# A change to a kernel

A Trainium2 kernel in Tile for eight cores. Each change is traced through the code before it is run; then its result is given, and at the end why.

## The inputs

From the reference program:

~~~python
kernel_name = 'mk_conv_seq_d2_conv_nchw256_57440d'
~~~

The reference program's inputs, by name, type and shape, before any split over the cores:

~~~text
x: bfloat16 [4, 256, 64, 64]
L0_conv_q_weight: bfloat16 [32, 256]
L0_conv_k_weight: bfloat16 [32, 256]
L0_conv_v_weight: bfloat16 [256, 256]
L0_conv_gamma: bfloat16 [1]
L1_conv_wf: bfloat16 [32, 256]
L1_conv_bf: bfloat16 [32]
L1_conv_wg: bfloat16 [32, 256]
L1_conv_bg: bfloat16 [32]
L1_conv_wh: bfloat16 [32, 256]
L1_conv_bh: bfloat16 [32]
L1_conv_wv: bfloat16 [256, 32]
L1_conv_bv: bfloat16 [256]
L1_conv_gamma: bfloat16 [1]
~~~

## The kernel

This version passes the check below.

~~~python
import concourse.bass as bass
import concourse.tile as tile
from concourse import mybir
from concourse.masks import make_identity
from concourse.libnrt import (
    PhysicalAddress,
    get_dma_mask_from_physical,
    logical_to_physical_core_id,
)
F32 = mybir.dt.float32
BF16 = mybir.dt.bfloat16
F16 = mybir.dt.float16
AF = mybir.ActivationFunctionType
OP = mybir.AluOpType
AX = mybir.AxisListType
ET = mybir.EngineType
HALF = 2048
QC = 256
NCH = HALF // QC
MS = 4096.0
PIECE = 512
def input_shard_spec():
    return {"x": (("core_a", "core_b"), None, None, None)}
def kernel(tc, ins, outs):
    nc = tc.nc
    out = outs[0].rearrange("b (t p) h w -> p b t (h w)", p=128)
    x = ins["x"].rearrange("b (t p) h w -> p (b t) (h w)", p=128)
    import contextlib
    with contextlib.ExitStack() as es:
        const = es.enter_context(tc.sbuf_pool(name="const", bufs=1))
        work = es.enter_context(tc.sbuf_pool(name="work", bufs=2))
        ppool = es.enter_context(tc.sbuf_pool(name="pp", bufs=4))
        ps_s = es.enter_context(tc.psum_pool(name="ps_s", bufs=2))
        ps_a = es.enter_context(tc.psum_pool(name="ps_a", bufs=1))
        ps_m = es.enter_context(tc.psum_pool(name="ps_m", bufs=2))
        pid = nc.sync.partition_id()
        half = pid % 2
        xsb = const.tile([128, 2, 2 * HALF], BF16, name="xsb")
        qk_nat = const.tile([64, 256], BF16, name="qk_nat")
        fgh_nat = const.tile([96, 256], BF16, name="fgh_nat")
        wv_nat = const.tile([128, 2, 256], BF16, name="wv_nat")
        wv1_nat = const.tile([128, 2, 32], BF16, name="wv1_nat")
        nc.scalar.dma_start(out=qk_nat[0:32], in_=ins["L0_conv_q_weight"][:, :])
        nc.scalar.dma_start(out=qk_nat[32:64], in_=ins["L0_conv_k_weight"][:, :])
        nc.scalar.dma_start(
            out=wv_nat[:],
            in_=ins["L0_conv_v_weight"][:, :].rearrange("(t p) c -> p t c", p=128),
        )
        for i, w in enumerate(["wf", "wg", "wh"]):
            nc.scalar.dma_start(
                out=fgh_nat[32 * i : 32 * i + 32], in_=ins["L1_conv_" + w][:, :]
            )
        nc.scalar.dma_start(
            out=wv1_nat[:],
            in_=ins["L1_conv_wv"][:, :].rearrange("(t p) c -> p t c", p=128),
        )
        for h, off in ((0, half * HALF), (1, (1 - half) * HALF)):
            for j in range(2):
                nc.sync.dma_start(
                    out=xsb[:, :, h * HALF + j * 1024 : h * HALF + (j + 1) * 1024],
                    in_=x[:, :, bass.ds(off + j * 1024, 1024)],
                )
        gam0 = const.tile([128, 1], BF16, name="gam0")
        gam1 = const.tile([128, 1], BF16, name="gam1")
        nc.gpsimd.dma_start(
            out=gam0[:], in_=ins["L0_conv_gamma"][:].unsqueeze(0).to_broadcast([128, 1])
        )
        nc.gpsimd.dma_start(
            out=gam1[:], in_=ins["L1_conv_gamma"][:].unsqueeze(0).to_broadcast([128, 1])
        )
        bcol = const.tile([128, 4], BF16, name="bcol")
        nc.gpsimd.memset(bcol[:], 0.0)
        nc.gpsimd.dma_start(out=bcol[0:32, 0:1], in_=ins["L1_conv_bf"][:].unsqueeze(1))
        nc.gpsimd.dma_start(out=bcol[64:96, 0:1], in_=ins["L1_conv_bf"][:].unsqueeze(1))
        nc.gpsimd.dma_start(out=bcol[0:32, 1:2], in_=ins["L1_conv_bg"][:].unsqueeze(1))
        nc.gpsimd.dma_start(out=bcol[0:32, 2:3], in_=ins["L1_conv_bh"][:].unsqueeze(1))
        bv_row = const.tile([1, 256], BF16, name="bv_row")
        nc.gpsimd.dma_start(out=bv_row[:], in_=ins["L1_conv_bv"][:].unsqueeze(0))
        identb = const.tile([128, 128], BF16, name="identb")
        identh = const.tile([128, 128], F16, name="identh")
        make_identity(nc, identb[:])
        make_identity(nc, identh[:])
        gam = const.tile([128, 2], F32, name="gam")
        nc.vector.tensor_copy(gam[:, 0:1], gam0[:])
        nc.vector.tensor_copy(gam[:, 1:2], gam1[:])
        bias = const.tile([128, 3], F32, name="bias")
        nc.vector.tensor_copy(bias[:, 0:2], bcol[:, 0:2])
        nc.vector.memset(bias[:, 2:3], 0.0)
        nc.vector.memset(bias[32:33, 1:3], MS)
        nc.vector.memset(bias[96:97, 2:3], MS)
        bh = const.tile([32, 1], BF16, name="bh")
        nc.vector.tensor_copy(bh[:], bcol[0:32, 2:3])
        flag_i = const.tile([1, 1], mybir.dt.int32, name="flag_i")
        ident1 = const.tile([128, 128], F32, name="ident1")
        nc.vector.tensor_copy(ident1[:], identb[:])
        ones = const.tile([128, 1], BF16, name="ones")
        nc.vector.memset(ones[:], 1.0)
        wq = const.tile([128, 2, 128], BF16, name="wq")
        wk = const.tile([128, 2, 192], BF16, name="wk")
        wf = const.tile([128, 2, 128], BF16, name="wf")
        wg = const.tile([128, 2, 128], BF16, name="wg")
        wh = const.tile([128, 2, 32], BF16, name="wh")
        wvT = const.tile([128, 2, 256], BF16, name="wvT")
        wv1 = const.tile([33, 256], F16, name="wv1")
        wv1b = const.tile([32, 256], BF16, name="wv1b")
        qa = const.tile([128, HALF], F16, name="qa")
        ka = const.tile([128, HALF], F16, name="ka")
        sq = const.tile([128, 2, HALF], BF16, name="sq")
        va = const.tile([128, 32, 258], F16, name="va")
        fa = const.tile([128, HALF], F16, name="fa")
        ga = const.tile([128, HALF], F16, name="ga")
        ha = const.tile([128, 32, 34], F16, name="ha")
        y16 = const.tile([128, 2, HALF], F16, name="y16")
        mxall = const.tile([128, 16, 8], F32, name="mxall")
        mx0 = const.tile([128, 16, 8], F32, name="mx0")
        mcol = [const.tile([128, 2, 128], F16, name=f"mcol{i}") for i in range(2)]
        gbuf = const.tile([128, 4, 8, 2, PIECE], BF16, name="gbuf")
        for t in (wq, wk, wf, wg):
            nc.vector.memset(t[:], 0.0)
        nc.gpsimd.memset(va[:, :, 256:257], 1.0)
        for t in mcol:
            nc.gpsimd.memset(t[:], 0.0)
        nc.gpsimd.memset(ga[64:128, :], 0.0)
        nc.gpsimd.memset(ga[96:97, :], MS)
        nc.gpsimd.memset(ha[:, :, 32:34], 1.0)
        def clamp_copy(eng, dst, src):
            eng(dst, src)
        def wt_qk():
            pt = ps_m.tile([128, 2, 64], BF16, name="pt", tag="ms")
            for c in range(2):
                nc.tensor.transpose(
                    pt[:, c, :], qk_nat[:, c * 128 : c * 128 + 128], identb[0:64, 0:64]
                )
            nc.vector.tensor_copy(wq[:, :, 0:32], pt[:, :, 0:32])
            nc.vector.tensor_copy(wq[:, :, 64:96], pt[:, :, 0:32])
            nc.vector.tensor_copy(wk[:, :, 64:96], pt[:, :, 32:64])
        def wt_v():
            pt = ps_m.tile([128, 2, 256], BF16, name="pt", tag="ms")
            for c in range(2):
                for o in range(2):
                    nc.tensor.transpose(
                        pt[:, c, o * 128 : o * 128 + 128],
                        wv_nat[:, o, c * 128 : c * 128 + 128],
                        identb[:],
                    )
            nc.vector.tensor_copy(wvT[:], pt[:])
        def wt_l1():
            pt = ps_m.tile([128, 2, 96], BF16, name="pt", tag="ms")
            for c in range(2):
                nc.tensor.transpose(
                    pt[:, c, :], fgh_nat[:, c * 128 : c * 128 + 128], identb[0:96, 0:96]
                )
            nc.vector.tensor_copy(wf[:, :, 0:32], pt[:, :, 0:32])
            nc.vector.tensor_copy(wf[:, :, 64:96], pt[:, :, 0:32])
            nc.vector.tensor_copy(wg[:, :, 0:32], pt[:, :, 32:64])
            nc.vector.tensor_copy(wh[:], pt[:, :, 64:96])
            pt = ps_m.tile([32, 256], BF16, name="pt", tag="ms")
            for c in range(2):
                nc.tensor.transpose(pt[:, c * 128 : c * 128 + 128], wv1_nat[:, c, :], identb[:])
            nc.vector.tensor_copy(wv1[0:32, :], pt[:])
            nc.vector.tensor_copy(wv1b[:], pt[:])
            pb = ps_m.tile([1, 256], F32, name="pb", tag="ms")
            nc.tensor.matmul(pb[:], bh[:], wv1b[:], start=True, stop=True)
            nc.vector.tensor_tensor(wv1[32:33, :], pb[:], bv_row[:], OP.add)
        def proj_q(j):
            js = slice(j * 512, j * 512 + 512)
            pq = ps_s.tile([128, 512], F32, name="pq", tag="s")
            for c in range(2):
                nc.tensor.matmul(pq[:], wq[:, c, :], xsb[:, c, js], start=(c == 0), stop=(c == 1))
            nc.vector.tensor_copy(qa[:, js], pq[:])
            nc.vector.tensor_tensor(sq[:, 0, js], qa[:, js], qa[:, js], OP.mult)
        def proj_k(j):
            js = slice(j * 512, j * 512 + 512)
            pk = ps_s.tile([128, 512], F32, name="pk", tag="s")
            for h in range(2):
                for c in range(2):
                    nc.tensor.matmul(
                        pk[:],
                        wk[:, c, 64:192] if h == 0 else wk[:, c, 0:128],
                        xsb[:, c, h * HALF + j * 512 : h * HALF + j * 512 + 512],
                        start=(h == 0 and c == 0), stop=(h == 1 and c == 1),
                    )
            nc.scalar.activation(ka[:, js], pk[:], AF.Identity, bias=bias[:, 2:3])
            nc.vector.tensor_tensor(sq[:, 1, js], ka[:, js], ka[:, js], OP.mult)
        vorder = [t for j in range(16) for t in (j, 16 + j)]
        def proj_v(i):
            pv = ps_m.tile([128, 2, 256], F32, name="pv", tag="ms")
            t0, t1 = vorder[2 * i], vorder[2 * i + 1]
            for k, t in enumerate((t0, t1)):
                for c in range(2):
                    nc.tensor.matmul(
                        pv[:, k, :], xsb[:, c, t * 128 : t * 128 + 128], wvT[:, c, :],
                        start=(c == 0), stop=(c == 1),
                    )
            eng = nc.vector.tensor_copy if i % 2 else nc.scalar.copy
            eng(va[:, bass.ds(t0, 2, step=16), 0:256], pv[:])
        def norms1():
            pn = ps_a.tile([128, 2, 16], F32, name="pn", tag="acc0")
            pn2 = ps_a.tile([128, 16], F32, name="pn2", tag="acc1")
            for t in range(16):
                ts = slice(t * 128, t * 128 + 128)
                for dst, a, r in ((pn[:, 0], 0, 0), (pn[:, 1], 1, 0), (pn2[:], 1, 64)):
                    nc.tensor.matmul(
                        dst[:, t : t + 1], sq[r : r + 32, a, ts], ones[r : r + 32, :],
                        start=True, stop=True,
                    )
            nm = work.tile([128, 3], F32, name="nm")
            nc.vector.reduce_max(nm[:, 0:2], pn[:], axis=AX.X)
            nc.vector.reduce_max(nm[:, 2:3], pn2[:], axis=AX.X)
            nc.vector.tensor_tensor(nm[:, 1:2], nm[:, 1:2], nm[:, 2:3], OP.max)
            return nm
        def norms2(nm):
            pr = ps_a.tile([1, 2, 128], F32, name="prn", tag="acc1")
            for k in range(2):
                nc.tensor.transpose(pr[:, k, :], nm[:, k : k + 1], ident1[:])
            n2 = work.tile([1, 2], F32, name="n2")
            nc.vector.reduce_max(n2[:], pr[:], axis=AX.X)
            fl = work.tile([1, 1], F32, name="fl")
            nc.vector.tensor_tensor(fl[:], n2[:, 0:1], n2[:, 1:2], OP.mult)
            nc.vector.tensor_scalar(flag_i[:], fl[:], 3600.0, None, OP.is_gt)
        def max_half(qt, kt, mx, t, jk, r):
            pm = ps_m.tile([128, 512], F32, name="pm", tag="ms")
            nc.tensor.matmul(
                pm[:],
                qt[64 * r : 64 * r + 64, t * 128 : t * 128 + 128],
                kt[64 * r : 64 * r + 64, jk * 512 : jk * 512 + 512],
                start=True, stop=True,
            )
            nc.vector.reduce_max(mx[:, t, 2 * jk + r : 2 * jk + r + 1], pm[:], axis=AX.X)
        def max_rows(qt, mx, c):
            mc = mcol[c % 2]
            mm = work.tile([128, 2], F32, name="mm", tag="mm", bufs=2)
            nc.vector.reduce_max(mm[:], mx[:, 2 * c : 2 * c + 2, :], axis=AX.X)
            nc.vector.tensor_scalar(
                mc[:, :, bass.ds(32, 2, step=64)],
                mm[:].unsqueeze(2).to_broadcast([128, 2, 2]),
                -1.0 / MS, None, OP.mult,
            )
        def max_rows2(qt, c):
            mc = mcol[c % 2]
            pr = ps_m.tile([128, 2, 128], F16, name="pr", tag="ms")
            for t in range(2):
                nc.tensor.transpose(pr[:, t, :], mc[:, t, :], identh[:])
            for r in (32, 96):
                nc.vector.tensor_copy(
                    qt[r : r + 1, c * QC : c * QC + QC],
                    pr[r : r + 1, :, :].rearrange("p a b -> p (a b)"),
                )
        stiles, ptiles, accs = {}, {}, {}
        def S(L, c, j):
            qt, kt = ((qa, ka), (fa, ga))[L]
            s = ps_s.tile([128, 2, 2, QC], F32, name="s", tag="s")
            for jj in range(2):
                for r in range(2):
                    k0 = (2 * j + jj) * 128
                    nc.tensor.matmul(
                        s[:, r, jj, :],
                        kt[64 * r : 64 * r + 64, k0 : k0 + 128],
                        qt[64 * r : 64 * r + 64, c * QC : c * QC + QC],
                        start=True, stop=True,
                    )
            p = ppool.tile([128, 2, 2, QC], BF16, name="p", tag="p")
            nc.scalar.activation(p[:], s[:], AF.Exp)
            ptiles[L, c, j] = p
        def PV(L, c, j):
            vt, nv = ((va, 257), (ha, 33))[L]
            if j == 0 and L == 0:
                accs[L, c] = [
                    ps_a.tile([128, nv], F32, name=f"acc{t}", tag=f"acc{t}") for t in range(2)
                ]
            elif j == 0:
                both = ps_a.tile([128, 2, 64], F32, name="both", tag=f"acc{c % 2}")
                accs[L, c] = [both[:, t, 0:nv] for t in range(2)]
            acc, p = accs[L, c], ptiles.pop((L, c, j))
            for t in range(2):
                for r in range(2):
                    for jj in range(2):
                        nc.tensor.matmul(
                            acc[t][:],
                            p[:, r, jj, t * 128 : t * 128 + 128],
                            vt[:, 16 * r + 2 * j + jj, 0:nv],
                            start=(j == 0 and r == 0 and jj == 0 and (L == 0 or t == 0)),
                            stop=(j == 7 and r == 1 and jj == 1),
                            **({} if L == 0 else dict(skip_group_check=True)),
                        )
        def norm_out(L, c):
            acc = accs.pop((L, c))
            nv = (256, 33)[L]
            os = []
            for t in range(2):
                rc = work.tile([128, 1], F32, name="rc", tag="rc", bufs=4)
                nc.vector.reciprocal(rc[:], acc[t][:, 256 - 224 * L : 257 - 224 * L])
                o = work.tile([128, nv], F16, name=f"o{L}", tag=f"o{L}", bufs=4)
                nc.vector.tensor_scalar(
                    o[:], acc[t][:, 0:nv], rc[:], gam[:, L : L + 1], OP.mult, OP.mult
                )
                os.append(o)
            return os
        def y_part(c, os):
            cs = slice(c * QC, c * QC + QC)
            pT = ps_m.tile([128, 2, QC], F16, name="pT", tag="ms")
            for t in range(2):
                for h in range(2):
                    nc.tensor.transpose(
                        pT[:, h, t * 128 : t * 128 + 128],
                        os[t][:, h * 128 : h * 128 + 128], identh[:],
                    )
            nc.vector.tensor_tensor(y16[:, :, cs], pT[:], xsb[:, :, cs], OP.add)
        def fgh_part(c):
            cs = slice(c * QC, c * QC + QC)
            pf = ps_m.tile([128, 2, QC], F32, name="pf", tag="ms")
            for w, k in ((wf, 0), (wg, 1)):
                for h in range(2):
                    nc.tensor.matmul(
                        pf[:, k, :], w[:, h, :], y16[:, h, cs], start=(h == 0), stop=(h == 1)
                    )
            ph = ps_m.tile([128, 2, 32], F32, name="ph", tag="ms")
            for t in range(2):
                for h in range(2):
                    q0 = c * QC + t * 128
                    nc.tensor.matmul(
                        ph[:, t, :], y16[:, h, q0 : q0 + 128], wh[:, h, :],
                        start=(h == 0), stop=(h == 1),
                    )
            nc.vector.tensor_scalar(ga[0:64, cs], pf[0:64, 1, :], bias[0:64, 1:2], None, OP.add)
            nc.vector.tensor_scalar(fa[:, cs], pf[:, 0, :], bias[:, 0:1], None, OP.add)
            nc.vector.tensor_copy(ha[:, 2 * c : 2 * c + 2, 0:32], ph[:])
        order = es.enter_context(
            tc.manual_schedule(engines={ET.PE, ET.Activation, ET.DVE})
        )
        wt_qk()
        for j in (0, 1):
            proj_q(j)
            proj_k(j)
        wt_v()
        for j in (2, 3):
            proj_q(j)
            proj_k(j)
        for i in range(3):
            proj_v(i)
        nm = norms1()
        for i in range(3, 6):
            proj_v(i)
        norms2(nm)
        for i in range(6, 16):
            proj_v(i)
        wt_l1()
        unsafe = nc.values_load(flag_i[:])
        with tc.If(unsafe > 0):
            for c in range(NCH):
                for t in (2 * c, 2 * c + 1):
                    for jk in range(4):
                        for r in range(2):
                            max_half(qa, ka, mx0, t, jk, r)
                max_rows(qa, mx0, c)
                max_rows2(qa, c)
        with tc.collective(
            replica_groups=[list(range(8))], shared_outs=[ga[:], ha[:], gbuf[:]], sems=8
        ) as cc:
            xs, outsem = cc.sems[0:4], cc.sems[4:8]
            def exchange(i):
                gs = slice(i * 512, i * 512 + 512)
                for arm in tc.SwitchCoreId([ET.Pool], n=128):
                    me = arm.pa
                    to = PhysicalAddress.from_phys(me.phys ^ 1)
                    mask = get_dma_mask_from_physical(me.phys, me.phys ^ 1)
                    kw = dict(
                        remote_sem=xs[i], pid=to.pnc, routing_id=to.rid, dma_engine_mask=mask
                    )
                    cc.remote_dma(ga[64:96, gs], ga[0:32, gs], **kw)
                    cc.remote_dma(
                        ha[:, 16 + 4 * i : 20 + 4 * i, :].rearrange("p a b -> p (a b)"),
                        ha[:, 4 * i : 4 * i + 4, :].rearrange("p a b -> p (a b)"),
                        **kw,
                    )
                cc.wait_inc(xs[i], 32, acquire=[ga[64:96, gs], ha[:, 16 + 4 * i : 20 + 4 * i, :]])
            todo = []
            done = set()
            def more(step, tiles, groups):
                for t in tiles:
                    for g in groups:
                        todo.extend((step, t, g, r) for r in range(2))
            S(0, 0, 0)
            S(0, 0, 1)
            pend = None
            for c in range(NCH):
                for j in range(8):
                    PV(0, c, j)
                    if j + 2 < 8:
                        S(0, c, j + 2)
                    elif c + 1 < NCH:
                        S(0, c + 1, j - 6)
                    if pend is not None:
                        if j == 0:
                            y_part(c - 1, pend)
                        elif j == 1:
                            fgh_part(c - 1)
                            pend = None
                            g = c // 2
                            k = 8 * c + j
                            if c % 2 == 0:
                                exchange(g - 1)
                                more(k + 1, range(2 * c - 2, 2 * c), range(g - 1))
                                more(k + 4, range(2 * c), [g - 1])
                            else:
                                more(k + 1, range(2 * c - 2, 2 * c), range(g))
                    if j != 0 or c == 0:
                        for _ in range(2):
                            if todo and todo[0][0] <= 8 * c + j:
                                u = todo.pop(0)[1:]
                                done.add(u)
                                max_half(fa, ga, mxall, *u)
                pend = norm_out(0, c)
            y_part(NCH - 1, pend)
            fgh_part(NCH - 1)
            exchange(3)
            def left(c):
                return [
                    (t, k, r)
                    for k in range(4) for t in (2 * c, 2 * c + 1) for r in range(2)
                    if (t, k, r) not in done
                ]
            def x0_part(os):
                px = ps_m.tile([33, QC], F16, name="px", tag="ms")
                for t in range(2):
                    nc.tensor.transpose(px[:, t * 128 : t * 128 + 128], os[t][:], identh[:])
                x0 = work.tile([33, QC], F16, name="x0", tag="x0")
                nc.vector.tensor_copy(x0[:], px[:])
                return x0
            ots = {}
            def out_part(c, x0):
                i = c // 2
                if c % 2 == 0:
                    ots[i] = work.tile([128, 2, PIECE], BF16, name="ot", tag="ot", bufs=2)
                ot = ots[i]
                po = ps_m.tile([128, 2, QC], F32, name="po", tag="ms")
                for h in range(2):
                    nc.tensor.matmul(
                        po[:, h, :], wv1[:, h * 128 : h * 128 + 128], x0[:], start=True, stop=True
                    )
                o0 = (c % 2) * QC
                nc.vector.tensor_tensor(
                    ot[:, :, o0 : o0 + QC], po[:], y16[:, :, c * QC : c * QC + QC], OP.add
                )
                if c % 2 == 0:
                    return
                nc.sync.dma_start(out=out[:, 0, :, i * PIECE : i * PIECE + PIECE], in_=ot[:])
                for arm in tc.SwitchCoreId([ET.Pool, ET.SP], n=256):
                    lg, node = arm.logical, arm.node_id_4
                    root = logical_to_physical_core_id(lg - lg % 8, node)
                    if lg % 8 == 0:
                        inc = 0
                        for r in range(1, 8):
                            src = logical_to_physical_core_id(lg + r, node)
                            inc += get_dma_mask_from_physical(src, root).bit_count()
                        cc.wait_inc(outsem[i], inc, acquire=[gbuf[:, i]])
                        for r in range(1, 8):
                            n0 = (r % 2) * HALF + i * PIECE
                            nc.sync.dma_start(
                                out=out[:, r // 2, :, n0 : n0 + PIECE], in_=gbuf[:, i, r]
                            )
                    else:
                        to = PhysicalAddress.from_phys(root)
                        cc.remote_dma(
                            gbuf[:, i, lg % 8].rearrange("p a b -> p (a b)"),
                            ot[:].rearrange("p a b -> p (a b)"),
                            remote_sem=outsem[i],
                            pid=to.pnc, routing_id=to.rid,
                            dma_engine_mask=get_dma_mask_from_physical(arm.pa.phys, root),
                        )
            fill, fill_due = [], {}
            for c in range(NCH):
                fill += [lambda u=u: max_half(fa, ga, mxall, *u) for u in left(c)]
                fill.append(lambda c=c: max_rows(fa, mxall, c))
                fill.append(lambda c=c: max_rows2(fa, c))
                if c == 0:
                    for f in fill:
                        f()
                    fill = []
                else:
                    due = len(fill)
                    fill_due[c] = due
            S(1, 0, 0)
            S(1, 0, 1)
            pend = None
            x0 = None
            ndone = 0
            for c in range(NCH):
                for j in range(8):
                    k = 8 * c + j
                    if j + 2 < 8:
                        S(1, c, j + 2)
                    elif c + 1 < NCH:
                        S(1, c + 1, j - 6)
                    PV(1, c, j)
                    if pend is not None and j == 2:
                        x0 = x0_part(pend)
                    elif pend is not None and j == 4:
                        out_part(c - 1, x0)
                        pend = None
                    want = max(
                        [-(-n * (k + 1) // (8 * cc_ - 3)) for cc_, n in fill_due.items() if cc_ > c],
                        default=0,
                    )
                    while ndone < min(want, len(fill)):
                        fill[ndone]()
                        ndone += 1
                pend = norm_out(1, c)
            out_part(NCH - 1, x0_part(pend))
~~~

## The check

Each version is built for the chip and then run in the instruction-level simulator with its race detector on. The run must end, and the outputs must be finite and agree with the reference within bounds. A version can fail by a data race, a semaphore race, a deadlock, NaN or inf, wrong values, a read of memory that it has not written, or a refusal by the build. The simulator fills memory that was never written with NaN and refuses most reads of bytes that still belong to an earlier tile. Tile gives a tile its slot at its first write; tiles of one tag take their slots in the order in which the code first writes them, while other ready work may be reordered; a deadlock over slots is found when the kernel is built. The race detector takes semaphore waits and drains, with what follows from them, as order. Queue order serves between TensorE's matmuls and transposes, except in the row-tile case below; on another engine it does not order a compute instruction's write after an earlier compute instruction's read, whatever the distance. It also counts as data races, when nothing orders them, two engines on one PSUM bank and 32-partition quadrant, reads included; two matmuls from different row tiles of one tiling mode into one bank and quadrant; and two Pool instructions in which different Q7 cores both read or both write the same 16 partitions, the cores being counted from each operand's start partition. A wait on an engine's compute instruction covers its earlier compute instructions. Most reads of SBUF or PSUM bytes last written under another tensor's name are refused, padding included.

## Change 1, to the kernel above

~~~diff
--- before.py
+++ after.py
@@ -31,8 +31,13 @@
         work = es.enter_context(tc.sbuf_pool(name="work", bufs=2))
         ppool = es.enter_context(tc.sbuf_pool(name="pp", bufs=4))
         ps_s = es.enter_context(tc.psum_pool(name="ps_s", bufs=2))
-        ps_a = es.enter_context(tc.psum_pool(name="ps_a", bufs=1))
-        ps_m = es.enter_context(tc.psum_pool(name="ps_m", bufs=2))
+        ps_b = es.enter_context(tc.psum_pool(name="ps_b", bufs=1))
+        scratch = {"tags": [0, 1, 2, 3], "n": 0}
+        def bank(shape, dt, name, tag=None):
+            if tag is None:
+                tag = scratch["tags"][scratch["n"] % len(scratch["tags"])]
+                scratch["n"] += 1
+            return ps_b.tile(shape, dt, name=name, tag=f"b{tag}")
         pid = nc.sync.partition_id()
         half = pid % 2
         xsb = const.tile([128, 2, 2 * HALF], BF16, name="xsb")
@@ -126,7 +131,7 @@
         def clamp_copy(eng, dst, src):
             eng(dst, src)
         def wt_qk():
-            pt = ps_m.tile([128, 2, 64], BF16, name="pt", tag="ms")
+            pt = bank([128, 2, 64], BF16, "pt")
             for c in range(2):
                 nc.tensor.transpose(
                     pt[:, c, :], qk_nat[:, c * 128 : c * 128 + 128], identb[0:64, 0:64]
@@ -135,7 +140,7 @@
             nc.vector.tensor_copy(wq[:, :, 64:96], pt[:, :, 0:32])
             nc.vector.tensor_copy(wk[:, :, 64:96], pt[:, :, 32:64])
         def wt_v():
-            pt = ps_m.tile([128, 2, 256], BF16, name="pt", tag="ms")
+            pt = bank([128, 2, 256], BF16, "pt")
             for c in range(2):
                 for o in range(2):
                     nc.tensor.transpose(
@@ -145,7 +150,7 @@
                     )
             nc.vector.tensor_copy(wvT[:], pt[:])
         def wt_l1():
-            pt = ps_m.tile([128, 2, 96], BF16, name="pt", tag="ms")
+            pt = bank([128, 2, 96], BF16, "pt")
             for c in range(2):
                 nc.tensor.transpose(
                     pt[:, c, :], fgh_nat[:, c * 128 : c * 128 + 128], identb[0:96, 0:96]
@@ -154,12 +159,12 @@
             nc.vector.tensor_copy(wf[:, :, 64:96], pt[:, :, 0:32])
             nc.vector.tensor_copy(wg[:, :, 0:32], pt[:, :, 32:64])
             nc.vector.tensor_copy(wh[:], pt[:, :, 64:96])
-            pt = ps_m.tile([32, 256], BF16, name="pt", tag="ms")
+            pt = bank([32, 256], BF16, "pt")
             for c in range(2):
                 nc.tensor.transpose(pt[:, c * 128 : c * 128 + 128], wv1_nat[:, c, :], identb[:])
             nc.vector.tensor_copy(wv1[0:32, :], pt[:])
             nc.vector.tensor_copy(wv1b[:], pt[:])
-            pb = ps_m.tile([1, 256], F32, name="pb", tag="ms")
+            pb = bank([1, 256], F32, "pb")
             nc.tensor.matmul(pb[:], bh[:], wv1b[:], start=True, stop=True)
             nc.vector.tensor_tensor(wv1[32:33, :], pb[:], bv_row[:], OP.add)
         def proj_q(j):
@@ -184,7 +189,7 @@
             nc.vector.tensor_tensor(sq[:, 1, js], ka[:, js], ka[:, js], OP.mult)
         vorder = [t for j in range(16) for t in (j, 16 + j)]
         def proj_v(i):
-            pv = ps_m.tile([128, 2, 256], F32, name="pv", tag="ms")
+            pv = bank([128, 2, 256], F32, "pv")
             t0, t1 = vorder[2 * i], vorder[2 * i + 1]
             for k, t in enumerate((t0, t1)):
                 for c in range(2):
@@ -195,8 +200,8 @@
             eng = nc.vector.tensor_copy if i % 2 else nc.scalar.copy
             eng(va[:, bass.ds(t0, 2, step=16), 0:256], pv[:])
         def norms1():
-            pn = ps_a.tile([128, 2, 16], F32, name="pn", tag="acc0")
-            pn2 = ps_a.tile([128, 16], F32, name="pn2", tag="acc1")
+            pn = bank([128, 2, 16], F32, "pn")
+            pn2 = bank([128, 16], F32, "pn2")
             for t in range(16):
                 ts = slice(t * 128, t * 128 + 128)
                 for dst, a, r in ((pn[:, 0], 0, 0), (pn[:, 1], 1, 0), (pn2[:], 1, 64)):
@@ -210,7 +215,7 @@
             nc.vector.tensor_tensor(nm[:, 1:2], nm[:, 1:2], nm[:, 2:3], OP.max)
             return nm
         def norms2(nm):
-            pr = ps_a.tile([1, 2, 128], F32, name="prn", tag="acc1")
+            pr = bank([1, 2, 128], F32, "prn")
             for k in range(2):
                 nc.tensor.transpose(pr[:, k, :], nm[:, k : k + 1], ident1[:])
             n2 = work.tile([1, 2], F32, name="n2")
@@ -219,7 +224,7 @@
             nc.vector.tensor_tensor(fl[:], n2[:, 0:1], n2[:, 1:2], OP.mult)
             nc.vector.tensor_scalar(flag_i[:], fl[:], 3600.0, None, OP.is_gt)
         def max_half(qt, kt, mx, t, jk, r):
-            pm = ps_m.tile([128, 512], F32, name="pm", tag="ms")
+            pm = bank([128, 512], F32, "pm")
             nc.tensor.matmul(
                 pm[:],
                 qt[64 * r : 64 * r + 64, t * 128 : t * 128 + 128],
@@ -236,9 +241,9 @@
                 mm[:].unsqueeze(2).to_broadcast([128, 2, 2]),
                 -1.0 / MS, None, OP.mult,
             )
-        def max_rows2(qt, c):
+        def max_rows2(qt, c, tag=None):
             mc = mcol[c % 2]
-            pr = ps_m.tile([128, 2, 128], F16, name="pr", tag="ms")
+            pr = bank([128, 2, 128], F16, "pr", tag)
             for t in range(2):
                 nc.tensor.transpose(pr[:, t, :], mc[:, t, :], identh[:])
             for r in (32, 96):
@@ -266,10 +271,10 @@
             vt, nv = ((va, 257), (ha, 33))[L]
             if j == 0 and L == 0:
                 accs[L, c] = [
-                    ps_a.tile([128, nv], F32, name=f"acc{t}", tag=f"acc{t}") for t in range(2)
+                    bank([128, nv], F32, f"acc{t}", 2 * (c % 2) + t) for t in range(2)
                 ]
             elif j == 0:
-                both = ps_a.tile([128, 2, 64], F32, name="both", tag=f"acc{c % 2}")
+                both = bank([128, 2, 64], F32, "both", c % 2)
                 accs[L, c] = [both[:, t, 0:nv] for t in range(2)]
             acc, p = accs[L, c], ptiles.pop((L, c, j))
             for t in range(2):
@@ -298,7 +303,7 @@
             return os
         def y_part(c, os):
             cs = slice(c * QC, c * QC + QC)
-            pT = ps_m.tile([128, 2, QC], F16, name="pT", tag="ms")
+            pT = bank([128, 2, QC], F16, "pT")
             for t in range(2):
                 for h in range(2):
                     nc.tensor.transpose(
@@ -308,13 +313,13 @@
             nc.vector.tensor_tensor(y16[:, :, cs], pT[:], xsb[:, :, cs], OP.add)
         def fgh_part(c):
             cs = slice(c * QC, c * QC + QC)
-            pf = ps_m.tile([128, 2, QC], F32, name="pf", tag="ms")
+            pf = bank([128, 2, QC], F32, "pf")
             for w, k in ((wf, 0), (wg, 1)):
                 for h in range(2):
                     nc.tensor.matmul(
                         pf[:, k, :], w[:, h, :], y16[:, h, cs], start=(h == 0), stop=(h == 1)
                     )
-            ph = ps_m.tile([128, 2, 32], F32, name="ph", tag="ms")
+            ph = bank([128, 2, 32], F32, "ph")
             for t in range(2):
                 for h in range(2):
                     q0 = c * QC + t * 128
@@ -384,6 +389,7 @@
             S(0, 0, 1)
             pend = None
             for c in range(NCH):
+                scratch["tags"] = [2 - 2 * (c % 2), 3 - 2 * (c % 2)]
                 for j in range(8):
                     PV(0, c, j)
                     if j + 2 < 8:
@@ -391,9 +397,9 @@
                     elif c + 1 < NCH:
                         S(0, c + 1, j - 6)
                     if pend is not None:
-                        if j == 0:
+                        if j == 1:
                             y_part(c - 1, pend)
-                        elif j == 1:
+                        elif j == 2:
                             fgh_part(c - 1)
                             pend = None
                             g = c // 2
@@ -404,7 +410,7 @@
                                 more(k + 4, range(2 * c), [g - 1])
                             else:
                                 more(k + 1, range(2 * c - 2, 2 * c), range(g))
-                    if j != 0 or c == 0:
+                    if j != 0 and j != 1:
                         for _ in range(2):
                             if todo and todo[0][0] <= 8 * c + j:
                                 u = todo.pop(0)[1:]
@@ -420,20 +426,20 @@
                     for k in range(4) for t in (2 * c, 2 * c + 1) for r in range(2)
                     if (t, k, r) not in done
                 ]
-            def x0_part(os):
-                px = ps_m.tile([33, QC], F16, name="px", tag="ms")
+            def x0_part(os, tag):
+                px = bank([33, QC], F16, "px", tag)
                 for t in range(2):
                     nc.tensor.transpose(px[:, t * 128 : t * 128 + 128], os[t][:], identh[:])
                 x0 = work.tile([33, QC], F16, name="x0", tag="x0")
                 nc.vector.tensor_copy(x0[:], px[:])
                 return x0
             ots = {}
-            def out_part(c, x0):
+            def out_part(c, x0, tag):
                 i = c // 2
                 if c % 2 == 0:
                     ots[i] = work.tile([128, 2, PIECE], BF16, name="ot", tag="ot", bufs=2)
                 ot = ots[i]
-                po = ps_m.tile([128, 2, QC], F32, name="po", tag="ms")
+                po = bank([128, 2, QC], F32, "po", tag)
                 for h in range(2):
                     nc.tensor.matmul(
                         po[:, h, :], wv1[:, h * 128 : h * 128 + 128], x0[:], start=True, stop=True
@@ -468,11 +474,17 @@
                             pid=to.pnc, routing_id=to.rid,
                             dma_engine_mask=get_dma_mask_from_physical(arm.pa.phys, root),
                         )
+            scratch["tags"] = [2, 3]
             fill, fill_due = [], {}
+            small = [0]
             for c in range(NCH):
-                fill += [lambda u=u: max_half(fa, ga, mxall, *u) for u in left(c)]
+                us = left(c)
+                fill += [
+                    lambda p=us[i : i + 2]: [max_half(fa, ga, mxall, *u) for u in p]
+                    for i in range(0, len(us), 2)
+                ]
                 fill.append(lambda c=c: max_rows(fa, mxall, c))
-                fill.append(lambda c=c: max_rows2(fa, c))
+                fill.append(lambda c=c: max_rows2(fa, c, small[0]))
                 if c == 0:
                     for f in fill:
                         f()
@@ -486,6 +498,7 @@
             x0 = None
             ndone = 0
             for c in range(NCH):
+                small[0] = (c + 1) % 2
                 for j in range(8):
                     k = 8 * c + j
                     if j + 2 < 8:
@@ -494,9 +507,9 @@
                         S(1, c + 1, j - 6)
                     PV(1, c, j)
                     if pend is not None and j == 2:
-                        x0 = x0_part(pend)
+                        x0 = x0_part(pend, (c + 1) % 2)
                     elif pend is not None and j == 4:
-                        out_part(c - 1, x0)
+                        out_part(c - 1, x0, (c + 1) % 2)
                         pend = None
                     want = max(
                         [-(-n * (k + 1) // (8 * cc_ - 3)) for cc_, n in fill_due.items() if cc_ > c],
@@ -506,4 +519,4 @@
                         fill[ndone]()
                         ndone += 1
                 pend = norm_out(1, c)
-            out_part(NCH - 1, x0_part(pend))
+            out_part(NCH - 1, x0_part(pend, 0), 0)
~~~

### Trace

1. Hunks in order.
 - Pools: `ps_a` (tags acc0, acc1) and `ps_m` (tag ms, 2 slots) become `ps_b`, bufs=1, with tags b0..b3 handed out by `bank`.
 - `wt_qk`, `wt_v`, `wt_l1`, `proj_v`, `norms1`, `norms2`, `max_half`: PSUM tiles take the next rotating tag.
 - `max_rows2`: optional fixed tag.
 - `PV`: L=0 accumulators in b(2*(c%2)+t); L=1 `both` in b(c%2).
 - `y_part`, `fgh_part`: rotating tag.
 - Layer 0 loop: the rotation becomes [2,3] or [0,1] by c; y_part moves to j=1, fgh_part to j=2, max_half work to j>=2.
 - `x0_part`, `out_part`: fixed tag argument.
 - Fill list: rotation [2,3], pairs of max_half, `small[0]` for the max_rows2 tag.
 - Layer 1 loop: tags (c+1)%2; the tail uses tag 0.

2. Space. `s` is [128,2,2,256] F32, 4096 bytes per partition, two banks, times 2 slots: 4 banks. `ps_b` has four tags of one slot. The largest tiles are `pm`, `pv`, `pf` and `po`, each 2048 bytes, one bank. Total 4+4 = 8 banks of the 8 per partition that the Trainium skill gives on its PSUM page. It fits exactly. No `ps_a` or `ps_m` use remains: all `pt`, `pb`, `pv`, `pn`, `pn2`, `prn`, `pm`, `pr`, `acc`, `both`, `pT`, `pf`, `ph`, `px`, `po` lines were changed.

3. `bank` itself: `if tag is None` lets tag 0 through, so `small[0]` = 0 gives b0 and not a rotating one. The comprehension in PV passes `2 * (c % 2) + t`, a number from 0 to 3.

4. Setup rotation over four tags: pt b0, pt b1, pv0..2 in b2, b3, b0; pn b1, pn2 b2; pv3..5 in b3, b0, b1; prn b2; pv6..15 in b3 onward, ending at index 20 = b0; wt_l1 takes b1, b2, b3. Is any tile still needed when its tag is taken again? norms1 has pn and pn2 live together, on different tags, and hands on only `nm` in SBUF. Each other tile is read by its own function before the next allocation of its tag. No hold crosses a reuse.

5. Row tiles in norms1: pn receives rows 0:32 only, pn2 rows 64:96 only, in b1 and b2. Separate banks, so no row-tile conflict.

6. The If block: 8*(16+1) = 136 tiles, a multiple of four, from b0. max_half r=0 and r=1 come from different row tiles but land in different tiles; a tag comes back only after the reduce_max that read the former tile, and the slot release makes the PE wait for that DVE read, which itself waited for the earlier matmul. That is semaphore order, not queue order. The `pr` of max_rows2 is read by both copies before reuse. PV(0,0,0) then takes b0 and b1 after releases that stem from inside the If. Tile tracks those accessors as it does for any tile. No hold is left.

7. Layer 0, c=0: accumulators b0, b1, rotation [2,3], todo empty, so nothing uses b2, b3. norm_out(0,0) reads b0, b1. c=1: accumulators b2, b3, rotation [0,1]. At j=1, y_part(0) takes pT in b0 or b1, both already read by `nc.vector.reciprocal` and the tensor_scalar of norm_out, earlier in DVE code order. At j=2, pf and ph are live together; with two tags and a counter that rises by one they differ. The pT tile, which may share a tag with ph, is read by the y16 add before. Could the manual order lock up? Every tile's last reader is placed in code before the next first write of its tag, so waits always point backwards.

8. Middle trip c=4: accumulators b0, b1; scratch of c=3 was [0,1], and its last max_half sits in j=7 of c=3, before PV(0,4,0). Scratch in c=4 is [2,3], the accumulators of c=3, read by norm_out(0,3) at the end of that trip. Does max_half at j=0 touch an accumulator bank? The condition `j != 0 and j != 1` only delays the work; even an earlier use would be after norm_out. Closed.

9. The exchange moved to j=2. c=2: fgh_part(0) ran in c=1 and fgh_part(1) just ran, so ga columns 0:512 and ha tiles 0..3 exist. `exchange(0)` follows in code. k=18, so group 0 for tiles 0..3 has step 22 and cannot run at k=18. c=4: exchange(1), older groups [0] for tiles 6, 7 at step 35; group 1 at step 38. c=7: g=3, groups 0..2, all exchanged by c=6. Every todo item follows its data.

10. Does the later start lose any maxima? Units not popped stay out of `done`, and `left(c)` lists all (t,k,r) not in it. Each of the 16*8 columns of mxall is written once, before max_rows reads the pair of t.

11. End of layer 0: c=7 uses accumulators b2, b3, scratch [0,1]; y_part(7) and fgh_part(7) use b0, b1. Then rotation [2,3] and the fills of c=0 run at once: max_half in b2, b3 after norm_out(0,7), max_rows2 in b0, whose former tile is fully read. `us[i : i + 2]` is evaluated as a default at lambda creation, so no late binding of i or us; an odd tail just gives a short slice.

12. Layer 1, c=0: both in b0, small 1. A fill pr for c=1 goes to b1. c=1: both in b1, whose former tiles are from c=0 and read; x0_part(pend,0) and out_part(0,x0,0) use b0, which held `both` of c=0, read by norm_out(1,0). Fill pr goes to b0. c=7: both b1, px and po b0, tail b0. Nothing takes b(c%2) while `both` is live, between PV j=0 and norm_out. Closed; no slot cycle.

13. Deadlines with pairs: `due = len(fill)` counts the new entries; for cc_=1, want reaches n at k+1 = 5, so j=4 of c=0, and S(1,1,0) comes at j=6. For cc_=7 at k+1 = 53, k=52 is c=6, j=4. S(1,7,0) follows at c=6, j=6. The fa rows 32 and 96 are written in time.

14. Accumulation bits: `both` starts only with t=0, r=0, jj=0, j=0; t=1 relies on that clear. The PSUM page of the Trainium skill says the first matmul clears the whole 2 KiB bank over the written quadrants and later ones overwrite where clear. Does another group enter this bank between j=0 and j=7? Step 12 shows none, so neither partial sum is reset. The L=0 accumulators each own a bank as well.

15. Bank conflicts and stale bytes: live tiles never share a bank. Each tile's reads cover what its matmuls or transposes wrote: pn all 16 columns, both 0:33 per t, px 33 rows, pr rows 32 and 96 of a full transpose. Transposes of 2-byte elements have even counts, so no half word is spoiled.

16. Weighing: the riskiest access is px, po and pr in the bank parity of the former `both`, and the acc banks turned scratch. `pend = norm_out(...)` at the end of each trip, plus the (c+1)%2 choice, closes both. No fault was found; the forecast is that the version passes.

Verdict before the run: it passes the check (chance of passing: 92 in 100).

### Result

The version passed the check.

## Why change 1 passed

A near version deadlocked:

~~~text
concourse.bass_interp.DeadlockException: Deadlock detected!
Tile pr_4306 (needed by I-4307, InstMatmult from kernel.py::248) is waiting for a slot of tag 'b0' of pool 'ps_b' (bufs=1); all of that tag's slots are held by both_3669.
If the tiles on a line above must be live at the same time, raise bufs= for their tag or give some of them another tag.
Core 0, ins I-4308, InstMatmult from kernel.py::248 deadlocked waiting for instruction I-4307, InstMatmult from kernel.py::248 to start in instruction I-4308
Core 0, ins I-4309, InstTensorCopy from kernel.py::250 deadlocked waiting for instruction I-4307, InstMatmult from kernel.py::248 to complete in instruction I-4309
[cut]
~~~

From that version to this one:

~~~diff
--- before.py
+++ after.py
@@ -477,4 +477,5 @@
             scratch["tags"] = [2, 3]
             fill, fill_due = [], {}
+            small = [0]
             for c in range(NCH):
                 us = left(c)
@@ -484,5 +485,5 @@
                 ]
                 fill.append(lambda c=c: max_rows(fa, mxall, c))
-                fill.append(lambda c=c: max_rows2(fa, c, c % 2))
+                fill.append(lambda c=c: max_rows2(fa, c, small[0]))
                 if c == 0:
                     for f in fill:
@@ -498,4 +499,5 @@
             ndone = 0
             for c in range(NCH):
+                small[0] = (c + 1) % 2
                 for j in range(8):
                     k = 8 * c + j
~~~

In layer 1 the fill list runs ahead of the chunk it serves, so a `max_rows2` tile can be due in a trip whose accumulator sits on the same tag. `both` holds b(c%2) from `PV(1, c, 0)` until `norm_out(1, c)` reads it at the trip's end, and each tag of `ps_b` has one slot.

The near version picked the tag from the chunk served, `c % 2`. Counting the units left by layer 0 gives 48 fill entries, with the `max_rows2` of chunk 4 as entry 22. In trip c=2, j=7, `want` is the ceiling of 48*24/53, which is 22. That tile then asks for b0 while `both` of c=2 holds b0, with `norm_out(1, 2)` still later in the manual order. The message says the same: `pr_4306` waits for tag 'b0', held by `both_3669`. It does not print the trip.

Here `small[0] = (c + 1) % 2` is set per trip and read when the lambda runs, so `pr` takes the other bank, whose last `both` has been read. `x0_part` and `out_part` use the same parity, and `max_half` keeps to b2 and b3. The deciding rule comes from the message and the code: under the manual order, a tile whose own reader is placed, on the same engine, before the last reader of the tile in its only slot can never start.

On a chip. No chip run of this version is shown, and a pass in the simulator leaves that open.

The trace in hindsight. The forecast was right. Step 12 decided it: it checks `px`, `po` and the fill `pr` against the live `both`; step 11 handles the default binding of the lambdas. The pass settles the slot-cycle doubts of steps 6, 7 and 12 for the build.

Step 8 is false in "its last max_half sits in j=7 of c=3". By then `todo` has received 8 units with step 22 and 4 with step 27. Trip c=2 takes 4 of them at j=6 and j=7, and c=3 takes the other 8 at j=2 to j=5, so the last one sits at j=5. The conclusion there is unaffected.

Step 13 puts both deadlines one step too late, because `want` rounds up. For cc_=1, with 4 entries, it reaches 4 at k+1 = 4, the ceiling of 16/5, so at j=3 of c=0. For cc_=7, with 48 entries, it reaches 48 at k+1 = 52, the ceiling of 2496/53, so at j=3 of c=6. Both come earlier than the step says, so its conclusion holds.

To carry over. When a PSUM pool is split into single-slot tags and deferred work allocates from it, work out the trip in which each deferred tile is actually issued, and choose its tag by the accumulator live in that trip rather than by the chunk it serves.
